# A change to a kernel

A Trainium2 kernel in raw Bass. Each change is traced through the code before it is run; then its result is given, and at the end why.

## The inputs

From the reference program:

~~~python
kernel_name = 'mk_seq_postln_d1_jaxref_r4_5ff5ba'
~~~

The reference program's inputs, by name, type and shape:

~~~text
L0_attn_x: float32 [4, 1024, 512]
L0_attn_wq: float32 [512, 512]
L0_attn_bq: float32 [512]
L0_attn_wk: float32 [512, 512]
L0_attn_bk: float32 [512]
L0_attn_wv: float32 [512, 512]
L0_attn_bv: float32 [512]
L0_attn_wo: float32 [512, 512]
L0_attn_bo: float32 [512]
L0_ffn_gate_w: float32 [8, 512]
L0_ffn_w_gate: float32 [8, 256, 512]
L0_ffn_w_up: float32 [8, 256, 512]
L0_ffn_w_down: float32 [8, 512, 256]
L0_ffn_sh_gate: float32 [512, 512]
L0_ffn_sh_up: float32 [512, 512]
L0_ffn_sh_down: float32 [512, 512]
L0_ffn_se_gate_w: float32 [1, 512]
~~~

## The kernel

This version passes the check below. Parts that the changes do not touch are left out, as marked.

~~~python
from contextlib import ExitStack
import concourse.bass as bass
from concourse import mybir
ALU = mybir.AluOpType
ACT = mybir.ActivationFunctionType
AX = mybir.AxisListType
F32 = mybir.dt.float32
F32R = mybir.dt.float32r
BF16 = mybir.dt.bfloat16
I32 = mybir.dt.int32
U32 = mybir.dt.uint32
P = 128
B, S, D = 4, 1024, 512
HEADS = 16
HD = D // HEADS
C = D // P
HG = P // HD
G = HEADS // HG
HALF = 512
NHALF = S // HALF
KT = S // P
EPS = 1e-5
STEPS = NHALF * KT
PROJ = 4
TILES = KT // NHALF
BLOCK_PRE = HG * TILES * NHALF
PRE = NHALF * BLOCK_PRE
SLOTS = 4
PROJ_FROM, PROJ_EVERY, PROJ_UNIT = 2, 3, 14
LOW_LATER = 2
ROW_SLOTS = (40, 63)
# ... lines 32 to 37 stand in the diff
TAIL_RING = 4
def side_plan(with_proj):
    plan = [[] for _ in range(STEPS * SLOTS)]
    room = sorted([*range(PRE_UNTIL), *PRE_TWICE])
    assert len(room) == PRE
    for u, slot in enumerate(room):
        plan[slot].append(("pre", u))
    if with_proj:
        for i in range(PROJ * C):
            slot = PROJ_FROM + PROJ_UNIT * (i // C) + PROJ_EVERY * (i % C)
            plan[slot].append(("proj", i))
            if i % C == C - 1:
                plan[slot + LOW_LATER].append(("low", i // C))
    for half, slot in enumerate(ROW_SLOTS):
        plan[slot].append(("row", half))
    place, count = {}, 0
    for slot in plan:
        for i, unit in enumerate(slot):
            place[unit] = count
            slot[i] = (*unit, count)
# ... lines 58 to 63 left out
def attention(nc, x, xT, wkqT, wvT, woT, bq, bk, bv, bo, x2, passed):
    inv_rows = nc.dram_tensor("inv_rows", (HG, HALF), F32, kind="Internal").ap()
    with ExitStack() as ctx:
        def sb(name, shape, dt=F32):
            return ctx.enter_context(nc.sbuf_tensor(name, shape, dt))
        def sem(name):
            return ctx.enter_context(nc.semaphore(name))
        ident = sb("ident", [P, P])
        ones = sb("ones", [P, HD])
        bkq = sb("bkq", [P, 2, G])
        bv_bc = sb("bv_bc", [P, D])
        bo_bc = sb("bo_bc", [P, D])
        stage = sb("stage", [P, 2, HALF])
        wkq_hi = sb("wkq_hi", [P, 2, C, P], F32R)
# ... lines 78 to 90 stand in the diff
        first_wv = ctx_sb[:, 0:2, :].rearrange("p g (a d) -> p (g a) d", d=D)
        def first_w(n):
            return ctx_sb[:, 2 + n, :].rearrange("p (s c o) -> p s c o", s=2, c=C)
        max_half = sb("max_half", [P, HG * KT, NHALF])
        max_q = sb("max_q", [P, HG * KT])
        max_row = sb("max_row", [HG * TILES, NHALF, P], F32R)
        x_nat = probs[:].rearrange("p a h d -> p (a h) d")
        assert 8 * HALF == KT * D
        res = sb("res", [P, 2, D])
        rsum, rinv = res[:, 0, :], res[:, 1, :]
        sum_few = sb("sum_few", [P, HALF // HD])
        inv_few = sb("inv_few", [P, HALF // HD])
# ... lines 103 to 109 left out
        ps_s = ctx.enter_context(nc.psum_tensor("ps_s", [P, RING, HALF], F32))
        ps_ctx = ctx.enter_context(nc.psum_tensor("ps_ctx", [P, HALF], F32))
        ps_sum = ctx.enter_context(nc.psum_tensor("ps_sum", [P, HALF], F32))
        ps_side = ctx.enter_context(nc.psum_tensor("ps_side", [P, TAIL_RING, HALF], F32))
        ps_proj = ps_side[:, SIDE_RING, :]
        const_in = sem("const_in")
        bias_in = sem("bias_in")
        passed_sp = sem("passed_sp")
# ... lines 118 to 120 left out
        w_split = sem("w_split")
# ... lines 122 to 129 left out
        proj_hi = sem("proj_hi")
        proj_free = sem("proj_free")
        stacked = [sem(f"stacked{h}") for h in range(HG)]
        max_made = sem("max_made")
        row_in = [sem(f"row_in{half}") for half in range(NHALF)]
        scores_ready = sem("scores_ready")
        probs_ready = sem("probs_ready")
        pv_done = sem("pv_done")
# ... lines 138 to 143 stand in the diff
        rinv_in = sem("rinv_in")
        ctx_done = sem("ctx_done")
        tail_ready = sem("tail_ready")
        tail_free = sem("tail_free")
# ... lines 148 to 151 left out
        var_made = sem("var_made")
        rstd_made = sem("rstd_made")
        x2_ready = sem("x2_ready")
        x2_out = [sem("x2_out0"), sem("x2_out1")]
# ... lines 156 to 163 stand in the diff
            return (m + 1) * SIDE
        def side_in(last, loc, slot):
            g, i = loc // STEPS, loc % STEPS * SLOTS + slot
            if last and g == G - 1:
                return []
            return (PLAN_LAST if last and g == G - 2 else PLAN)[i]
        def places(last, g):
            return PLACE_LAST if last and g == G - 2 else PLACE
        def prologue():
            chunks = [(t, c, None) for t in range(KT) for c in range(C)]
            units = [(0, 0, what) for slot in PLAN for what in slot]
            first = len(chunks) // 4
            yield from chunks[:first]
            done = first
            for i, unit in enumerate(units):
                yield unit
                while done < len(chunks) and (done - first) * len(units) <= i * (len(chunks) - first):
                    yield chunks[done]
                    done += 1
        @block.sync
        def _(sp):
            def load_w(b, n, g):
                for sel in range(2):
                    if g == 1:
                        sp.wait_ge(x_split, b * CHUNKS + 2 * CHUNKS)
                    else:
                        sp.wait_ge(w_split, 2 * n)
                    sp.dma_start(stage[:, sel, :].rearrange("p (c o) -> p c o", c=C), wkqT[g, :, sel]).then_inc(w_in[sel], 16)
            def load_x(b, n, pieces):
                for i in pieces:
                    c, half = i % C, i // C
                    if i < 2:
                        sp.wait_ge(w_split, 2 * n + i + 1)
                    else:
                        sp.wait_ge(x_split, b * CHUNKS + i - 1)
                    sp.sem_inc(passed_sp, 1)
# ... lines 200 to 219 stand in the diff
                    sp.dma_start(to[:, h, :].rearrange("a (j q) -> a j q", q=P).bitcast(F32),
                                 max_row[h * TILES:(h + 1) * TILES, half, :].bitcast(F32)).then_inc(row_in[half], 16)
            def row(m, g, half, last):
                sp.wait_ge(side_free, base_of(m) + places(last, g)[("row", half)] + 1)
                send_rows((g + 1) % 2, half)
            def invert(k, first=False):
                sp.wait_ge(sum_taken, k + 1)
                for h in range(HG):
                    sp.dma_start(sum_few[h * HD:(h + 1) * HD, :],
                                 rsum[h * HD:h * HD + 1, :].rearrange("a (p j) -> a p j", p=HD)).then_inc(few_in, 16)
                sp.wait_ge(inverted, k + 1)
                sp.sem_inc(passed_sp, 1)
                if not first:
                    sp.wait_ge(ctx_done, k)
                sp.dma_start(inv_rows.rearrange("h (p j) -> (h p) j", p=HD), inv_few[:]).then_inc(rows_out, 16)
                sp.wait_ge(rows_out, 16 * (k + 1))
                sp.sem_inc(passed_sp, 1)
                for h in range(HG):
                    sp.dma_start(rinv[h * HD:(h + 1) * HD, :],
                                 inv_rows[h].partition_broadcast(HD)).then_inc(rinv_in, 16)
            def body(b, m, g, last):
                if g:
                    invert((b * G + g) * NHALF - 1)
                if g == 0:
                    sp.wait_ge(x2_out[1], 16 * (b * (KT // 2) + 1))
                    sp.sem_inc(passed_sp, 1)
                invert((b * G + g) * NHALF, g == 0)
                if not (last and g == G - 1):
                    row(m, g, 0, last)
                if not (last and g > 0):
                    load_w(b, m + 3, (g + 3) % G)
                x_chunks = g == 1 and not last
# ... lines 252 to 267 stand in the diff
                                     "a (t p) d -> p (a t) d", p=P)).then_inc(xnat_in[i], 16)
                for t in range(KT):
                    store(b, t)
            def store(b, t):
# ... lines 272 to 274 left out
            for i in range(2):
                sp.sem_inc(x2_out[i], 16)
            sp.dma_start(first_w(0), wkqT[0]).then_inc(x_first[0], 16)
            for i in range(4):
                c, half = i % 2 * 2, i // 2
                sp.dma_start(x_nat[:, 2 * i:2 * i + 2, :],
                             xT[0, :, c:c + 2, half * HALF:(half + 1) * HALF]).then_inc(x_first[i], 16)
                if i == 1:
                    for sel, src in ((0, bk), (1, bq)):
# ... lines 284 to 290 stand in the diff
            load_w(-1, 2, 2)
            spread(1, 1)
            row(-1, -1, 1, False)
            with sp.Fori(0, B - 1) as b:
                for g in range(G):
                    body(b, b * G + g, g, False)
# ... lines 297 to 303 stand in the diff
        def _(pool):
            nc.gpsimd.memset(ident[:], 0.0).then_inc(const_set, 1)
            pool.wait_ge(const_set, 1)
            nc.gpsimd.affine_select(out=ident[:], in_=ident[:], compare_op=ALU.not_equal, fill=1.0, base=0,
                                    pattern=[[-1, P]], channel_multiplier=1).then_inc(const_set, 1)
            pool.wait_ge(const_set, 2)
            nc.gpsimd.memset(ones[:], 1.0).then_inc(const_set, 1)
            for i in range(2):
                pool.wait_ge(const_set, 3 + i)
                nc.gpsimd.memset(k_stack[i][3 * HD:3 * HD + 1, :, :].bitcast(F32), 1.0).then_inc(const_set, 1)
# ... lines 314 to 319 left out
                nc.gpsimd.tensor_tensor(lo, raw, hi.bitcast(F32), ALU.subtract).then_inc(done, 1)
            def split_w(n):
                for sel in range(2):
                    pool.wait_ge(w_in[sel], 16 * (n - 1))
# ... lines 324 to 331 stand in the diff
                    at = (slice(None), c, slice(half * HALF, (half + 1) * HALF))
                    split(x_hi[at], x_lo[at], stage[:, i % 2, :], x_high, b * CHUNKS + i + 1, x_split)
            def projected(n):
                pool.wait_ge(proj_ready, PROJ * (n + 1))
            def normalise(b, g, half):
                k = (b * G + g) * NHALF + half
                out = ctx_sb[:, g, half * HALF:(half + 1) * HALF]
                pool.wait_ge(rinv_in, 16 * HG * (k + 1))
                nc.gpsimd.tensor_tensor(out, out, rinv, ALU.mult).then_inc(ctx_done, 1)
            def add_bo(b):
                for t in range(KT + 1):
                    if t < KT:
                        pool.wait_ge(xnat_in[t // 2], 16 * (b + 1))
                        nc.gpsimd.tensor_tensor(x_nat[:, t, :], x_nat[:, t, :], bo_bc[:],
                                                ALU.add).then_inc(xbias, 1)
# ... lines 347 to 355 left out
            projected(0)
            nc.gpsimd.tensor_copy(wkq_hi[:], first_w(1)).then_inc(w_high, 2)
            pool.wait_ge(w_high, 4)
            nc.gpsimd.tensor_tensor(wkq_lo[:], first_w(1), wkq_hi[:].bitcast(F32), ALU.subtract).then_inc(w_split, 2)
# ... lines 360 to 375 stand in the diff
                batch(b, False)
            batch(B - 1, True)
        @block.tensor
        def _(pe):
            def three(out, terms, first, last):
                for i, (w, m) in enumerate(terms):
                    done = nc.tensor.matmul(out, w, m, start=first and i == 0, stop=last and i == 2)
                return done
            def piece(n, u, c, bank):
                sel, half = u // 2, u % 2
                wh, wl = wkq_hi[:, sel, c, :], wkq_lo[:, sel, c, :]
                xh = x_hi[:, c, half * HALF:(half + 1) * HALF]
                xl = x_lo[:, c, half * HALF:(half + 1) * HALF]
                done = three(bank, ((wh, xh), (wl, xh), (wh, xl)), c == 0, c == C - 1)
                if c == C - 1:
                    done.then_inc(proj_ready, 1)
            def side_unit(b, m, g, kind, u, place):
                at = base_of(m) + place
                bank = ps_side[:, (base_of(g) + place) % SIDE_RING, :]
                par = (g + 1) % 2
                if kind == "proj":
                    n, i, c = m + 2, u // C, u % C
                    if i == 0 and c == 0:
                        pe.wait_ge(w_split, 2 * n + 2)
                    if c == 0:
                        pe.wait_ge(proj_free, PROJ * n + i)
                    if g == 2 and i < NHALF:
                        pe.wait_ge(x_split, (b + 1) * CHUNKS + i * C + c + 1)
                    piece(n, i, c, ps_proj)
                elif kind == "pre":
                    qh, h, j, half = u // BLOCK_PRE, u // (TILES * NHALF) % HG, u // NHALF % TILES, u % NHALF
                    t = qh * TILES + j
                    if qh == 0 and j == 0 and half == 0:
                        pe.wait_ge(stacked[h], SPREAD * (m + 2))
                    if not (isinstance(at, int) and at < SIDE_RING):
                        pe.wait_ge(side_free, at - SIDE_RING + 1)
                    nc.tensor.matmul(bank, q_stack[par][0:3 * HD, h, t * P:(t + 1) * P],
                                     k_stack[par][0:3 * HD, h, half * HALF:(half + 1) * HALF],
                                     start=True, stop=True).then_inc(side_ready, 1)
                elif kind == "row":
                    pe.wait_ge(side_free, at - SIDE_RING + 1)
                    pe.wait_ge(max_made, NHALF * (m + 1) + u + 1)
                    nc.tensor.transpose(bank[0:HG * TILES, 0:P], max_q[:, u * HG * TILES:(u + 1) * HG * TILES],
                                        ident[:]).then_inc(side_ready, 1)
            def scores(b, loc, h):
                g, half, kt = loc // STEPS, loc // KT % NHALF, loc % KT
                par = g % 2
                if loc % KT == 0 and h == 0:
                    pe.wait_ge(row_in[half], 16 * HG * (b * G + g + 1))
                if loc * HG + h >= RING:
                    pe.wait_ge(probs_ready, b * HEADS_B + loc * HG + h - RING + 1)
# ... lines 427 to 447 stand in the diff
                for c in chunks:
                    xh, xl = x_hi[:, c, t * P:(t + 1) * P], x_lo[:, c, t * P:(t + 1) * P]
                    wh, wl = wv_hi[:, c, :], wv_lo[:, c, :]
# ... lines 451 to 460 stand in the diff
                for loc in range(BSTEPS):
                    g = loc // STEPS
                    for slot in range(SLOTS):
                        if loc + 1 < BSTEPS:
                            scores(b, loc + 1, slot)
                        if loc == 0 and slot == 0:
                            pe.wait_ge(tail_free, b * TAIL + KT)
# ... lines 468 to 475 stand in the diff
                if u >= 2:
                    pe.wait_ge(proj_free, u - 1)
                for c in range(C):
                    pe.wait_ge(x_split, u % 2 * C + c + 1)
                    piece(0, u, c, ps_side[:, u % 2, :])
            pe.wait_ge(wv_split, C)
            pe.wait_ge(const_set, 5)
            for t, c, what in prologue():
                if what is None:
# ... lines 485 to 491 stand in the diff
            with pe.Fori(0, B - 1) as b:
                batch(b, False)
# ... lines 494 to 503 stand in the diff
                    if t in (5, 6) and t - 5 + RING < HG:
# ... lines 505 to 514 stand in the diff
                sel, half = u // 2, u % 2
                act.wait_ge(proj_ready, PROJ * n + u + 1)
# ... lines 517 to 523 stand in the diff
                    high(m + 2, u // C, ps_proj, (g + 2) % G)
            def exps(b, loc, h):
# ... lines 526 to 531 stand in the diff
                                     ACT.Exp, scale=HD ** -0.5).then_inc(probs_ready, 1)
            def take(b, loc):
                k = b * G * NHALF + loc // KT
                g, half = loc // STEPS, loc // KT % NHALF
# ... lines 536 to 542 stand in the diff
                    act.wait_ge(x2_out[0], 16 * (b * (KT // 2) + 1))
                nc.scalar.activation(rsum, ps_sum[:], ACT.Identity).then_inc(sum_taken, 1)
            def norm(b, t):
                s = t % 2
                act.wait_ge(rstd_made, 2 * (b * KT + t + 1))
                nc.scalar.activation(res[:, s, :], res[:, s, :], ACT.Identity, bias=shift[:, s, :],
                                     scale=rstd[:, s, :]).then_inc(x2_ready, 1)
            def batch(b, last):
                for loc in range(BSTEPS):
                    g = loc // STEPS
                    for slot in range(SLOTS):
                        if loc + 1 < BSTEPS:
                            exps(b, loc + 1, slot)
                        for kind, u, place in side_in(last, loc, slot):
# ... lines 557 to 561 left out
            for i in range(CHUNKS):
                c, half = i % C, i // C
                act.wait_ge(x_first[i // 2], 32 if i < 2 else 16)
                nc.scalar.activation(x_hi[:, c, half * HALF:(half + 1) * HALF], x_nat[:, i, :],
                                     ACT.Copy).then_inc(x_high, 1)
            act.wait_ge(bias_in, 32)
            for u in range(PROJ):
                high(0, u, ps_side[:, u % 2, :], 0)
# ... lines 570 to 574 left out
            for h in range(HG):
                exps(0, 0, h)
            with act.Fori(0, B - 1) as b:
# ... lines 578 to 582 left out
            batch(B - 1, True)
            for t in range(KT):
                norm(B - 1, t)
        @block.vector
        def _(dve):
            def low(n, u, bank, g):
                sel, half = u // 2, slice(u % 2 * HALF, (u % 2 + 1) * HALF)
                dve.wait_ge(proj_hi, n * PROJ + u + 1)
# ... lines 591 to 598 stand in the diff
                bank = ps_side[:, (base_of(g) + place) % SIDE_RING, :]
                if kind == "low":
                    low(m + 2, u, ps_proj, (g + 2) % G)
                elif kind == "pre":
                    dve.wait_ge(side_ready, at + 1)
                    nc.vector.reduce_max(max_half[:, u // 2, u % 2:u % 2 + 1], bank, AX.X).then_inc(side_free, 1)
                    if u % BLOCK_PRE == BLOCK_PRE - 1:
                        n = HG * TILES
                        part = slice(u // BLOCK_PRE * n, (u // BLOCK_PRE + 1) * n)
                        dve.wait_ge(side_free, at + 1)
                        nc.vector.tensor_reduce(out=max_q[:, part], in_=max_half[:, part], axis=AX.X, op=ALU.max,
                                                negate=True).then_inc(max_made, 1)
                elif kind == "row":
                    dve.wait_ge(side_ready, at + 1)
                    if not (isinstance(m, int) and m < 0):
                        dve.wait_ge(row_in[u], 16 * HG * (m + 1))
                    nc.vector.tensor_copy(max_row[:, u, :], bank[0:HG * TILES, 0:P]).then_inc(side_free, 1)
            def invert(k, first=False):
                dve.wait_ge(few_in, 16 * HG * (k + 1))
# ... lines 618 to 629 stand in the diff
                                invert(k if half == 0 else k - NHALF, half == 0 and g == 0)
            def v_tile(u, t, bank):
                dve.wait_ge(tail_ready, u + 1)
                nc.vector.tensor_tensor(v_sb[:, t, :], bank, bv_bc[:], ALU.add).then_inc(tail_free, 1)
            def o_tile(u, b, t, bank):
                s = t % 2
                k = b * KT + t
                dve.wait_ge(tail_ready, u + 1)
                dve.wait_ge(xbias, k + 1)
                dve.wait_ge(x2_out[s], 16 * (b * (KT // 2) + t // 2 + 1))
                if t == 1:
                    dve.wait_ge(ctx_done, (b + 1) * G * NHALF)
                nc.vector.tensor_tensor(res[:, s, :], bank, x_nat[:, t, :], ALU.add).then_inc(tail_free, 1)
                dve.wait_ge(tail_free, u + 1)
                nc.vector.bn_stats(stats[:, s, :], res[:, s, :]).then_inc(ln_chain, 1)
                dve.wait_ge(const_in, CONSTS)
                dve.wait_ge(ln_chain, k + 1)
                nc.vector.bn_aggr(mv[:, s, :], stats[:, s, :]).then_inc(aggr_made, 1)
                dve.wait_ge(aggr_made, k + 1)
                nc.vector.tensor_scalar(minus_mean[:, s, :], mv[:, s, 0:1], -1.0, None, ALU.mult)
                nc.vector.tensor_scalar(var_eps[:, s, :], mv[:, s, 1:2], EPS, None, ALU.add).then_inc(var_made, 1)
            dve.wait_ge(w_high, 2)
            nc.vector.tensor_tensor(wkq_lo[:], first_w(0), wkq_hi[:].bitcast(F32), ALU.subtract).then_inc(w_split, 2)
            for i in range(CHUNKS):
                at = (slice(None), i % C, slice(i // C * HALF, (i // C + 1) * HALF))
                dve.wait_ge(x_high, i + 1)
                nc.vector.tensor_tensor(x_lo[at], x_nat[:, i, :], x_hi[at].bitcast(F32),
                                        ALU.subtract).then_inc(x_split, 1)
            dve.wait_ge(bias_in, 32)
            for u in range(PROJ):
                low(0, u, ps_side[:, u % 2, :], 0)
# ... lines 661 to 663 left out
            dve.wait_ge(const_in, CONSTS)
# ... lines 665 to 670 left out
            with dve.Fori(0, B - 1) as b:
                batch(b, False)
                for t in range(KT):
                    v_tile(b * TAIL + KT + t, t, ps_side[:, t % TAIL_RING, :])
                    if t == 2:
                        invert((b + 1) * G * NHALF - 1)
                for t in range(KT):
                    o_tile(b * TAIL + 2 * KT + t, b, t, ps_side[:, (KT + t) % TAIL_RING, :])
            b = B - 1
            batch(b, True)
            invert((b + 1) * G * NHALF - 1)
            for t in range(KT):
                o_tile(b * TAIL + KT + t, b, t, ps_side[:, t % TAIL_RING, :])
TOKENS = B * S
TT = TOKENS // P
# ... lines 686 to 693 left out
def in_groups(eng, group):
    last = TT // 4 - 1
# ... lines 696 to 700 left out
    group(last - 1, 0, False, False)
    group(last, 1, False, True)
def scores(nc, x2, shared, stage, rw, weights_hi_lo, route, sgate_all, ident):
    with ExitStack() as ctx:
        def sb(name, shape, dt=F32):
            return ctx.enter_context(nc.sbuf_tensor(name, shape, dt))
        def sem(name):
            return ctx.enter_context(nc.semaphore(name))
# ... lines 709 to 711 left out
        x_t = sb("x_r", [P, 4, D])
# ... lines 713 to 716 left out
        ps_t = ctx.enter_context(nc.psum_tensor("pr_t", [P, 4, D], F32))
# ... lines 718 to 731 left out
        def _(sp):
# ... lines 733 to 738 left out
            sp.dma_start(stage[:, 0], shared[0]).then_inc(st_in[0], 16)
# ... lines 740 to 742 left out
            for k in range(1, 3):
                sp.dma_start(stage[:, k], shared[k]).then_inc(st_in[k], 16)
# ... lines 745 to 749 left out
        def _(pool):
            nc.gpsimd.memset(rw_raw[:], 0.0).then_inc(rw_zero, 1)
            for i in range(3 * C):
# ... lines 753 to 755 left out
                nc.gpsimd.tensor_copy(hi, stage[:, k, c, :]).then_inc(st_high, 1)
                pool.wait_ge(st_high, i + 1)
                nc.gpsimd.tensor_tensor(lo, stage[:, k, c, :], hi.bitcast(F32), ALU.subtract).then_inc(st_split, 1)
        @block.tensor
        def _(pe):
# ... lines 761 to 769 left out
            def score(q, g):
# ... lines 771 to 774 left out
                for c in range(C):
                    xh, xl = xT_hi[:, g, c, :], xT_lo[:, g, c, :]
                    for i, (w, m) in enumerate(((rw_hi, xh), (rw_lo, xh), (rw_hi, xl))):
# ... lines 778 to 780 left out
            def back(q, g):
# ... lines 782 to 784 left out
                pe.sem_inc(passed, 1)
# ... lines 786 to 788 left out
            def group(q, g, first, last):
                if first:
                    for s in range(4):
                        turn(q, s)
                if not last:
                    for s in range(4):
                        turn(q + 1, s)
                if first:
                    pe.wait_ge(rw_split, 1)
                score(q, g)
                if not first:
                    back(q - 1, 1 - g)
                if last:
# ... lines 802 to 804 left out
        def _(act):
# ... lines 806 to 812 left out
            def group(q, g, first, last):
                if first:
                    high(q, g)
                if not last:
# ... lines 817 to 823 left out
        def _(dve):
# ... lines 825 to 841 left out
            def group(q, g, first, last):
                if first:
                    low(q, g)
                if not last:
                    low(q + 1, 1 - g)
                take(q, g)
                if not first:
                    read(q - 1)
                if last:
# ... lines 851 to 855 left out
            nc.vector.tensor_scalar(sgate_all[:], th[:], 0.5, 0.5, ALU.mult, ALU.add).then_inc(gate_done, 1)
COVER = 12
EXPERT_SLOTS = 16 * (NT // 4)
def combine_plan():
# ... lines 860 to 868 left out
    return steps, {t: q for q, (t, _) in enumerate(order)}
COMBINE_STEPS, COMBINE_AT = combine_plan()
def feed_forward(nc, x2, sgu_hi, sgu_lo, sd_hi, sd_lo, wgu, wd, base, y, gu_sb, wd_sb, route, sgate_all, weights, pos,
                 tile_expert, table, ident, out, passed):
    with ExitStack() as ctx:
        def sb(name, shape, dt=F32):
            return ctx.enter_context(nc.sbuf_tensor(name, shape, dt))
        def sem(name):
            return ctx.enter_context(nc.semaphore(name))
        def psum(name, shape):
            return ctx.enter_context(nc.psum_tensor(name, shape, F32))
        x_t = sb("x_t", [P, 4, D])
        xT_hi = sb("xT_hi", [P, 2, C, P], F32R)
        xT_lo = sb("xT_lo", [P, 2, C, P], F32R)
        act_g = sb("act_g", [P, 2, D])
        hid = sb("hid", [P, 2, D])
        hT_hi = sb("hT_hi", [P, 2, C, P], F32R)
        hT_lo = sb("hT_lo", [P, 2, C, P], F32R)
        out_t = sb("out_t", [P, 2, D])
        who_all = sb("who_all", [P, NT], I32)
        x_g = sb("x_g", [P, 4, D])
# ... lines 890 to 893 left out
        y_t = sb("y_t", [P, 4, D])
# ... lines 895 to 914 left out
        acc = gu_sb[:, 0:4, 2, :]
# ... lines 916 to 923 left out
        ps_t = psum("ps_t", [P, 2, D])
        ps_gu = psum("ps_gu", [P, 2, D])
        ps_hts = psum("ps_hts", [P, 2, D])
        ps_d = psum("ps_d", [P, 2, D])
# ... lines 928 to 1041 left out
        def _(pool):
# ... lines 1043 to 1057 left out
            pool.sem_inc(passed, 1)
# ... lines 1059 to 1064 left out
            pool.sem_inc(passed, 1)
            for t in range(NT):
                if t >= 4:
                    pool.wait_ge(et_ready, t - 3)
                    pool.sem_inc(passed, 1)
# ... lines 1070 to 1081 left out
            pool.sem_inc(passed, 1)
# ... lines 1083 to 1093 left out
        def _(pe):
# ... lines 1095 to 1105 left out
            def three(out, a, b, c, last_c):
                for i, (w, m) in enumerate(((a[0], b[0]), (a[1], b[0]), (a[0], b[1]))):
# ... lines 1108 to 1142 left out
            def expert_turn(t, s):
# ... lines 1144 to 1146 left out
                elif t == 0:
# ... lines 1148 to 1152 left out
            def expert_up(t, s, e):
# ... lines 1154 to 1156 left out
                elif t == 0:
# ... lines 1158 to 1163 left out
            def expert_turn_hidden(t, s):
# ... lines 1165 to 1167 left out
                elif t == 0:
# ... lines 1169 to 1173 left out
            def expert_down(t, s, e):
# ... lines 1175 to 1177 left out
                elif t == 0:
# ... lines 1179 to 1186 left out
            def step(t, first, last):
                if first:
                    turn(t)
                up(t)
                if not last:
                    turn(t + 1)
                if not first:
# ... lines 1194 to 1226 left out
        def _(act):
# ... lines 1228 to 1259 left out
            def norm(t):
# ... lines 1261 to 1263 left out
                nc.scalar.activation(res[:, s, :], res[:, s, :], ACT.Identity, bias=shift_by[:, s, :],
# ... lines 1265 to 1290 left out
        def _(dve):
# ... lines 1292 to 1309 left out
            def finish(t):
# ... lines 1311 to 1315 left out
                nc.vector.scalar_tensor_tensor(out=out_t[:, t % 2, :], in0=ps_d[:, t % 2, :], scalar=sgate_all[:, t:t + 1],
                                               in1=x_t[:, t % 4, :], op0=ALU.mult, op1=ALU.add).then_inc(base_done, 1)
# ... lines 1318 to 1338 left out
            def combine(t, stored):
# ... lines 1340 to 1346 left out
                nc.vector.scalar_tensor_tensor(out=acc[:, s, :], in0=y_g[:, s, 0, :], scalar=weights[:, 0, t:t + 1],
                                               in1=b_t[:, t % 4, :] if stored else out_t[:, t % 2, :],
                                               op0=ALU.mult, op1=ALU.add).then_inc(first_added, 1)
# ... lines 1350 to 1352 left out
                nc.vector.scalar_tensor_tensor(out=res[:, s, :], in0=y_g[:, s, 1, :], scalar=weights[:, 1, t:t + 1],
                                               in1=acc[:, s, :], op0=ALU.mult, op1=ALU.add).then_inc(added, 1)
# ... lines 1355 to 1360 left out
                nc.vector.tensor_scalar(var_eps[:, s, :], mv[:, s, 1:2], EPS, None, ALU.add).then_inc(var_made, 1)
# ... lines 1362 to 1369 left out
            def pick(scores, largest, chosen):
                link(v.tensor_reduce(out=largest[:], in_=scores, axis=AX.X, op=ALU.max))
                link(v.tensor_tensor(big[0], scores, over_experts(largest[:]), ALU.is_equal))
                link(v.scalar_tensor_tensor(out=big[0], in0=big[0], scalar=-float(E), in1=expert[:],
                                            op0=ALU.mult, op1=ALU.add))
                link(v.tensor_reduce(out=col[2][:], in_=big[0], axis=AX.X, op=ALU.min))
                link(v.tensor_scalar(col[2][:], col[2][:], float(E), None, ALU.add))
# ... lines 1377 to 1382 left out
            def second_choice():
                link(v.tensor_scalar(big[1], one[:, 0], -3.0e38, None, ALU.mult))
                link(v.tensor_scalar(big[2], one[:, 0], -3.0e38, 3.0e38, ALU.mult, ALU.add))
                link(v.tensor_tensor(big[1], big[1], big[2], ALU.add))
                link(v.tensor_tensor(big[1], route[:, :, 0:E], big[1], ALU.min))
                pick(big[1], col[1], one[:, 1])
                link(v.tensor_tensor(big[4], one[:, 0], one[:, 1], ALU.add))
# ... lines 1390 to 1392 left out
            def count():
                dve.wait_ge(exp_done, 1)
                link(v.tensor_scalar(col[6][:], col[4][:], 1.0, None, ALU.add))
# ... lines 1396 to 1399 left out
                src, dst = big[0], big[1]
                first = src
                step = 1
                bufs = [big[1], big[2]]
                while step < TT:
                    dst = bufs[0]
                    bufs.reverse()
                    link(v.tensor_tensor(dst[:, step:, :], src[:, step:, :], src[:, :TT - step, :], ALU.add))
                    link(v.tensor_copy(dst[:, :step, :], src[:, :step, :]))
                    src = dst
# ... lines 1410 to 1480 left out
def moe(nc, x2, shg, shu, shd, rw, wgu, wd, out, passed):
# ... lines 1482 to 1484 left out
    with ExitStack() as ctx:
# ... lines 1486 to 1500 left out
        gu_sb = ctx.enter_context(nc.sbuf_tensor("gu_sb", [P, E, C, 2 * H], F32))
        wd_sb = ctx.enter_context(nc.sbuf_tensor("wd_sb", [P, E, CH, D], F32))
# ... lines 1503 to 1506 left out
        stage = wd_sb[:].rearrange("p e c d -> p (e c) d")[:, 0:3 * C, :].rearrange("p (k c) d -> p k c d", k=3)
# ... lines 1508 to 1515 left out
def kernel(L0_attn_x, L0_attn_wq, L0_attn_bq, L0_attn_wk, L0_attn_bk, L0_attn_wv, L0_attn_bv, L0_attn_wo,
# ... lines 1517 to 1527 left out
    kq = np.stack([turned(L0_attn_wk), turned(L0_attn_wq)])
# ... lines 1529 to 1552 left out
~~~

## The check

Each version is built for the chip and then run in the instruction-level simulator with its race detector on. The run must end, and the outputs must be finite and agree with the reference within bounds. A version can fail by a data race, a semaphore race, a deadlock, NaN or inf, wrong values, a read of memory that it has not written, or a refusal by the build. The simulator fills memory that was never written with NaN and refuses most reads of bytes that still belong to an earlier tile. The race detector takes semaphore waits and drains, with what follows from them, as order. Queue order serves between TensorE's matmuls and transposes, except in the row-tile case below; on another engine it does not order a compute instruction's write after an earlier compute instruction's read, whatever the distance. It also counts as data races, when nothing orders them, two engines on one PSUM bank and 32-partition quadrant, reads included; two matmuls from different row tiles of one tiling mode into one bank and quadrant; and two Pool instructions in which different Q7 cores both read or both write the same 16 partitions, the cores being counted from each operand's start partition. A wait on an engine's compute instruction covers its earlier compute instructions. Most reads of SBUF or PSUM bytes last written under another tensor's name are refused, padding included.

## Change 1, to the kernel above

~~~diff
--- before.py
+++ after.py
@@ -32,6 +32,12 @@
 PRE_TWICE = (15, 31, 47)
 PRE_UNTIL = 61
 INVERT = (36, 24)
+FOLD = 2
+FOLD_DVE = 0
+NORM_AFTER, SPLIT_W_AFTER = (11, 9), 13
+X_AFTER = {(1, 15): (0, 1), (2, 1): (2, 3), (2, 3): (4, 5), (2, 5): (6, 7)}
+def folds(loc):
+    return loc // FOLD * (FOLD - 1) + max(loc % FOLD, 1)
 EXPS_BETWEEN = {3: (0, 1), 4: (2,), 5: (3,)}
 RING = 2
 SIDE_RING = 3
@@ -78,13 +84,15 @@
         wkq_lo = sb("wkq_lo", [P, 2, C, P], F32R)
         wv_hi = sb("wv_hi", [P, C, D], F32R)
         wv_lo = sb("wv_lo", [P, C, D], F32R)
-        wo = sb("wo", [P, C, D])
+        acc = sb("acc", [P, HG, HALF])
+        wo = acc
         x_hi = sb("x_hi", [P, C, S], F32R)
         x_lo = sb("x_lo", [P, C, S], F32R)
-        kq_hi = sb("kq_hi", [P, 2, S], F32R)
-        kq_lo = sb("kq_lo", [P, 2, S], F32R)
-        k_stack = [sb(f"k_stack{i}", [P, HG, S], F32R) for i in range(2)]
-        q_stack = [sb(f"q_stack{i}", [P, HG, S], F32R) for i in range(2)]
+        kq = sb("kq", [P, 4, S], F32R)
+        K_LO, K_HI, Q_HI, Q_LO = range(4)
+        HI, LO = (K_HI, Q_HI), (K_LO, Q_LO)
+        kq_stack = [sb(f"kq_stack{i}", [P, 2, HG, S], F32R) for i in range(2)]
+        k_stack, q_stack = [[stack[:, sel] for stack in kq_stack] for sel in range(2)]
         v_sb = sb("v_sb", [P, KT, D])
         probs = sb("probs", [P, 2, HG, HALF])
         ctx_sb = sb("ctx_sb", [P, G, S])
@@ -138,6 +146,10 @@
         ctx_made = sem("ctx_made")
         ctx_taken = sem("ctx_taken")
         sum_taken = sem("sum_taken")
+        sum_done = sem("sum_done")
+        folded = sem("folded")
+        folded_dve = sem("folded_dve")
+        wo_in = sem("wo_in")
         few_in = sem("few_in")
         inverted = sem("inverted")
         rows_out = sem("rows_out")
@@ -156,8 +168,11 @@
         block = ctx.enter_context(nc.Block())
         BSTEPS = G * STEPS
         HEADS_B = HG * BSTEPS
-        SPREAD = 16 * 6
-        CONSTS = 16 * 3
+        SPREAD = 16 * 3
+        CONSTS = 16 * 2
+        SUMS = BSTEPS // FOLD
+        FOLDS = SUMS * (FOLD - 1)
+        FOLD_POOL = HG - FOLD_DVE
         TAIL = 2 * KT
         CHUNKS = C * NHALF
         def base_of(m):
@@ -200,20 +215,16 @@
                     sp.dma_start(stage[:, i % 2, :],
                                  xT[bass.ds(b, 1), :, c, half * HALF:(half + 1) * HALF].rearrange(
                                      "a p t -> (a p) t")).then_inc(x_in[i % 2], 16)
-            def spread(n, par, m=None, between=()):
+            def spread(n, par, m=None):
                 sp.wait_ge(proj_free, PROJ * (n + 1))
                 sp.sem_inc(passed_sp, 1)
                 for h in range(HG):
                     if m is not None:
                         sp.wait_ge(scores_ready, HG * (STEPS * (m + 1) - 1) + h + 1)
                         sp.sem_inc(passed_sp, 1)
-                    for sel, dst, parts in ((0, k_stack[par], (kq_hi, kq_lo, kq_hi)),
-                                            (1, q_stack[par], (kq_hi, kq_hi, kq_lo))):
-                        for r, part in enumerate(parts):
-                            sp.dma_start(dst[r * HD:(r + 1) * HD, h, :].bitcast(F32),
-                                         part[h * HD:(h + 1) * HD, sel, :].bitcast(F32)).then_inc(stacked[h], 16)
-                    for chunk in between[h:h + 1]:
-                        chunk()
+                    for r, parts in enumerate((slice(K_HI, Q_HI + 1), slice(K_LO, Q_HI + 1, 2), slice(K_HI, Q_LO + 1, 2))):
+                        sp.dma_start(kq_stack[par][r * HD:(r + 1) * HD, :, h, :].bitcast(F32),
+                                     kq[h * HD:(h + 1) * HD, parts, :].bitcast(F32)).then_inc(stacked[h], 16)
             def send_rows(par, half):
                 to = q_stack[par][3 * HD:3 * HD + 1, :, half * HALF:(half + 1) * HALF]
                 for h in range(HG):
@@ -252,16 +263,22 @@
                 if x_chunks:
                     load_x(b + 1, m + 3, range(2))
                 if not (last and g >= G - 2):
-                    spread(m + 2, g % 2, m, [
-                        lambda i=i: load_x(b + 1, m + 3, [i]) for i in range(2, 2 + HG)] if x_chunks else ())
+                    spread(m + 2, g % 2, m)
+                if x_chunks:
+                    load_x(b + 1, m + 3, range(2, 4))
                 if not (last and g == G - 1):
                     row(m, g, 1, last)
                 if x_chunks:
-                    load_x(b + 1, m + 3, range(2 + HG, CHUNKS))
-            def tail(b):
+                    load_x(b + 1, m + 3, range(4, CHUNKS))
+                if last and g == 1:
+                    sp.wait_ge(w_split, 2 * B * G)
+                    sp.dma_start(stage[:], woT[:, 0:2, :]).then_inc(wo_in, 16)
+            def tail(b, last=False):
+                sp.wait_ge(sum_done, (b + 1) * SUMS)
+                sp.sem_inc(passed_sp, 1)
+                first = 2 if last else 0
+                sp.dma_start(wo[:, first:C, :], woT[:, first:C, :]).then_inc(wo_in, 16)
                 invert((b + 1) * G * NHALF - 1)
-                sp.wait_ge(pv_done, (b + 1) * BSTEPS)
-                sp.sem_inc(passed_sp, 1)
                 for i in range(KT // 2):
                     sp.dma_start(x_nat[:, 2 * i:2 * i + 2, :],
                                  x[bass.ds(b, 1), 2 * i * P:(2 * i + 2) * P, :].rearrange(
@@ -284,7 +301,7 @@
                         sp.dma_start(bkq[:, sel, :], src).then_inc(bias_in, 16)
             sp.dma_start(first_wv, wvT).then_inc(wv_in, 16)
             sp.dma_start(first_w(1), wkqT[1]).then_inc(wv_in, 16)
-            for t, src in ((bv_bc[:], bv.partition_broadcast(P)), (bo_bc[:], bo.partition_broadcast(P)), (wo[:], woT)):
+            for t, src in ((bv_bc[:], bv.partition_broadcast(P)), (bo_bc[:], bo.partition_broadcast(P))):
                 sp.dma_start(t, src).then_inc(const_in, 16)
             spread(0, 0)
             row(-1, -1, 0, False)
@@ -297,7 +314,7 @@
                 tail(b)
             for g in range(G):
                 body(B - 1, (B - 1) * G + g, g, True)
-            tail(B - 1)
+            tail(B - 1, True)
             for i in range(2):
                 sp.wait_ge(x2_out[i], 16 * (B * KT // 2 + 1))
         @block.gpsimd
@@ -324,8 +341,8 @@
                     pool.sem_inc(passed, 1)
                     split(wkq_hi[:, sel], wkq_lo[:, sel], stage[:, sel, :].rearrange("p (c o) -> p c o", c=C),
                           w_high, 2 * n + sel + 1, w_split)
-            def split_x(b):
-                for i in range(CHUNKS):
+            def split_x(b, chunks):
+                for i in chunks:
                     c, half = i % C, i // C
                     pool.wait_ge(x_in[i % 2], 16 * ((b - 1) * (CHUNKS // 2) + i // 2 + 1))
                     pool.sem_inc(passed, 1)
@@ -360,16 +377,32 @@
             projected(1)
             split_w(2)
             pool.wait_ge(const_in, CONSTS)
+            def fold(b, loc):
+                i, j = loc // FOLD, loc % FOLD
+                for h in range(FOLD_POOL):
+                    pool.wait_ge(probs_ready, b * HEADS_B + HG * loc + h + 1)
+                    if j == 1 and i and h == 0:
+                        pool.wait_ge(sum_done, b * SUMS + i)
+                    if j == 1 and i == 0 and h == 0:
+                        pool.wait_ge(tail_free, b * TAIL + KT)
+                    if j > 1:
+                        pool.wait_ge(folded, (b * FOLDS + folds(loc) - 2) * FOLD_POOL + h + 1)
+                    nc.gpsimd.tensor_tensor(acc[:, h, :], probs[:, (loc - 1) % 2, h, :] if j == 1 else acc[:, h, :],
+                                            probs[:, loc % 2, h, :], ALU.add).then_inc(folded, 1)
             def batch(b, last):
-                for g in range(G):
-                    if g:
+                for loc in range(BSTEPS):
+                    g, at = loc // STEPS, loc % STEPS
+                    if loc % FOLD:
+                        fold(b, loc)
+                    if at == NORM_AFTER[1] and g:
                         normalise(b, g - 1, 1)
-                    normalise(b, g, 0)
-                    if not (last and g > 0):
+                    if at == NORM_AFTER[0]:
+                        normalise(b, g, 0)
+                    if at == SPLIT_W_AFTER and not (last and g > 0):
                         projected(b * G + g + 2)
                         split_w(b * G + g + 3)
-                    if g == 1 and not last:
-                        split_x(b + 1)
+                    if (g, at) in X_AFTER and not last:
+                        split_x(b + 1, X_AFTER[g, at])
                 normalise(b, G - 1, 1)
                 add_bo(b)
             with pool.Fori(0, B - 1) as b:
@@ -427,21 +460,27 @@
                 nc.tensor.matmul(ps_s[:, (loc * HG + h) % RING, :], k_stack[par][0:3 * HD + 1, h, kt * P:(kt + 1) * P],
                                  q_stack[par][0:3 * HD + 1, h, half * HALF:(half + 1) * HALF],
                                  start=True, stop=True).then_inc(scores_ready, 1)
-            def weighted(b, loc, is_sum):
-                g, half, kt = loc // STEPS, loc // KT % NHALF, loc % KT
-                out = ps_sum if is_sum else ps_ctx
-                if not is_sum:
-                    pe.wait_ge(probs_ready, b * HEADS_B + HG * (loc + 1))
+            def weighted(b, loc):
+                g, kt = loc // STEPS, loc % KT
+                pe.wait_ge(probs_ready, b * HEADS_B + HG * (loc + 1))
                 if kt == 0 and loc:
-                    pe.wait_ge(sum_taken if is_sum else ctx_taken, b * G * NHALF + loc // KT)
+                    pe.wait_ge(ctx_taken, b * G * NHALF + loc // KT)
                 for h in range(HG):
-                    lhsT = ones[:] if is_sum else v_sb[:, kt, (g * HG + h) * HD:(g * HG + h + 1) * HD]
-                    done = nc.tensor.matmul(out[h * HD:(h + 1) * HD, :], lhsT, probs[:, loc % 2, h, :],
-                                            start=kt == 0, stop=kt == KT - 1)
-                if is_sum:
-                    done.then_inc(pv_done, 1)
-                elif kt == KT - 1:
-                    done.then_inc(ctx_made, 1)
+                    done = nc.tensor.matmul(ps_ctx[h * HD:(h + 1) * HD, :],
+                                            v_sb[:, kt, (g * HG + h) * HD:(g * HG + h + 1) * HD],
+                                            probs[:, loc % 2, h, :], start=kt == 0, stop=kt == KT - 1)
+                done.then_inc(pv_done, 1)
+            def row_sums(b, loc):
+                kt = loc % KT
+                pe.wait_ge(folded, (b * FOLDS + folds(loc)) * FOLD_POOL)
+                if FOLD_DVE:
+                    pe.wait_ge(folded_dve, (b * FOLDS + folds(loc)) * FOLD_DVE)
+                if kt == FOLD - 1 and loc >= KT:
+                    pe.wait_ge(sum_taken, b * G * NHALF + loc // KT)
+                for h in range(HG):
+                    done = nc.tensor.matmul(ps_sum[h * HD:(h + 1) * HD, :], ones[:], acc[:, h, :],
+                                            start=kt == FOLD - 1, stop=kt == KT - 1)
+                done.then_inc(sum_done, 1)
             def v_tile(u, t, bank, ring, chunks=range(C)):
                 if not (isinstance(u, int) and u < ring) and 0 in chunks:
                     pe.wait_ge(tail_free, u - ring + 1)
@@ -451,10 +490,10 @@
                     done = three(bank, ((xh, wh), (xl, wh), (xh, wl)), c == 0, c == C - 1)
                 if C - 1 in chunks:
                     done.then_inc(tail_ready, 1)
-            def o_tile(u, t, bank):
+            def o_tile(u, t, bank, parts):
                 pe.wait_ge(tail_free, u - TAIL_RING + 1)
                 for g in range(G):
-                    done = nc.tensor.matmul(bank, ctx_sb[:, g, t * P:(t + 1) * P], wo[:, g, :],
+                    done = nc.tensor.matmul(bank, ctx_sb[:, g, t * P:(t + 1) * P], parts[g],
                                             start=g == 0, stop=g == G - 1)
                 done.then_inc(tail_ready, 1)
             def batch(b, last):
@@ -468,8 +507,9 @@
                         for kind, u, place in side_in(last, loc, slot):
                             side_unit(b, b * G + g, g, kind, u, place)
                         if slot == SLOTS - 1:
-                            weighted(b, loc, False)
-                            weighted(b, loc, True)
+                            weighted(b, loc)
+                            if loc % FOLD == FOLD - 1:
+                                row_sums(b, loc)
             for i in range(2):
                 pe.wait_ge(w_split, 2)
             for u in range(PROJ):
@@ -485,7 +525,6 @@
                     v_tile(t, t, ps_s[:, t % RING, :], RING, [c])
                 else:
                     side_unit(-1, -1, -1, *what)
-            pe.wait_ge(const_in, CONSTS)
             pe.wait_ge(tail_free, KT)
             for h in range(HG):
                 scores(0, 0, h)
@@ -494,10 +533,12 @@
                 pe.wait_ge(side_free, base_of(b * G + G))
                 for t in range(KT):
                     v_tile(b * TAIL + KT + t, t, ps_side[:, t % TAIL_RING, :], TAIL_RING)
+                pe.wait_ge(wo_in, 16 * (b + 1))
                 for t in range(KT):
                     if t % (KT // NHALF) == 0:
                         pe.wait_ge(ctx_done, (b + 1) * G * NHALF - (t == 0))
-                    o_tile(b * TAIL + 2 * KT + t, t, ps_side[:, (KT + t) % TAIL_RING, :])
+                    o_tile(b * TAIL + 2 * KT + t, t, ps_side[:, (KT + t) % TAIL_RING, :],
+                           [wo[:, g, :] for g in range(G)])
                     if t == 4:
                         for h in range(RING):
                             scores(b + 1, 0, h)
@@ -505,10 +546,12 @@
                         scores(b + 1, 0, t - 5 + RING)
             b = B - 1
             batch(b, True)
+            pe.wait_ge(wo_in, 16 * (B + 1))
             for t in range(KT):
                 if t % (KT // NHALF) == 0:
                     pe.wait_ge(ctx_done, (b + 1) * G * NHALF - (t == 0))
-                o_tile(b * TAIL + KT + t, t, ps_side[:, t % TAIL_RING, :])
+                o_tile(b * TAIL + KT + t, t, ps_side[:, t % TAIL_RING, :],
+                       [stage[:, 0, :], stage[:, 1, :], wo[:, 2, :], wo[:, 3, :]])
         @block.scalar
         def _(act):
             def high(n, u, bank, g):
@@ -517,7 +560,7 @@
                 if not (isinstance(n, int) and n == 0):
                     for s in stacked:
                         act.wait_ge(s, SPREAD * n)
-                nc.scalar.activation(kq_hi[:, sel, half * HALF:(half + 1) * HALF], bank, ACT.Identity,
+                nc.scalar.activation(kq[:, HI[sel], half * HALF:(half + 1) * HALF], bank, ACT.Identity,
                                      bias=bkq[:, sel, g:g + 1]).then_inc(proj_hi, 1)
             def side_unit(m, g, kind, u, place):
                 if kind == "proj" and u % C == C - 1:
@@ -526,6 +569,10 @@
                 act.wait_ge(scores_ready, b * HEADS_B + HG * loc + h + 1)
                 if loc >= 2:
                     act.wait_ge(pv_done, b * BSTEPS + loc - 1)
+                    if h < FOLD_POOL:
+                        act.wait_ge(folded, (b * FOLDS + folds(loc - 2) - 1) * FOLD_POOL + h + 1)
+                    else:
+                        act.wait_ge(folded_dve, (b * FOLDS + folds(loc - 2) - 1) * FOLD_DVE + h - FOLD_POOL + 1)
                 elif h == 0:
                     act.wait_ge(tail_free, b * TAIL + KT // 2 * (loc + 1))
                 nc.scalar.activation(probs[:, loc % 2, h, :], ps_s[:, (loc * HG + h) % RING, :],
@@ -536,7 +583,7 @@
                 act.wait_ge(ctx_made, k + 1)
                 nc.scalar.activation(ctx_sb[:, g, half * HALF:(half + 1) * HALF], ps_ctx[:],
                                      ACT.Identity).then_inc(ctx_taken, 1)
-                act.wait_ge(pv_done, b * BSTEPS + loc + 1)
+                act.wait_ge(sum_done, b * SUMS + (loc + 1) // FOLD)
                 if loc >= KT:
                     act.wait_ge(few_in, 16 * HG * k)
                 else:
@@ -591,8 +638,8 @@
                 if not (isinstance(n, int) and n == 0):
                     for s in stacked:
                         dve.wait_ge(s, SPREAD * n)
-                nc.vector.scalar_tensor_tensor(out=kq_lo[:, sel, half], in0=bank, scalar=bkq[:, sel, g:g + 1],
-                                               in1=kq_hi[:, sel, half].bitcast(F32), op0=ALU.add,
+                nc.vector.scalar_tensor_tensor(out=kq[:, LO[sel], half], in0=bank, scalar=bkq[:, sel, g:g + 1],
+                                               in1=kq[:, HI[sel], half].bitcast(F32), op0=ALU.add,
                                                op1=ALU.subtract).then_inc(proj_free, 1)
             def side_unit(m, g, kind, u, place):
                 at = base_of(m) + place
@@ -618,12 +665,26 @@
                 if not first:
                     dve.wait_ge(rows_out, 16 * k)
                 nc.vector.reciprocal(inv_few[:], sum_few[:]).then_inc(inverted, 1)
+            def fold(b, loc):
+                i, j = loc // FOLD, loc % FOLD
+                for h in range(FOLD_POOL, HG):
+                    dve.wait_ge(probs_ready, b * HEADS_B + HG * loc + h + 1)
+                    if j == 1 and i and h == FOLD_POOL:
+                        dve.wait_ge(sum_done, b * SUMS + i)
+                    if j == 1 and i == 0 and h == FOLD_POOL:
+                        dve.wait_ge(tail_free, b * TAIL + KT)
+                    if j > 1:
+                        dve.wait_ge(folded_dve, (b * FOLDS + folds(loc) - 2) * FOLD_DVE + h - FOLD_POOL + 1)
+                    nc.vector.tensor_tensor(acc[:, h, :], probs[:, (loc - 1) % 2, h, :] if j == 1 else acc[:, h, :],
+                                            probs[:, loc % 2, h, :], ALU.add).then_inc(folded_dve, 1)
             def batch(b, last):
                 for loc in range(BSTEPS):
                     g = loc // STEPS
                     for slot in range(SLOTS):
                         for kind, u, place in side_in(last, loc, slot):
                             side_unit(b * G + g, g, kind, u, place)
+                        if slot == 1 and loc % FOLD:
+                            fold(b, loc)
                         for half, at in enumerate(INVERT):
                             k = (b * G + g) * NHALF + half
                             if loc % STEPS * SLOTS + slot == at and (g or half == 0):
~~~

### Trace

**Step 1. The hunks in order.**
- Constants: `FOLD = 2`, `FOLD_DVE = 0`, `NORM_AFTER`, `X_AFTER`, and `folds(loc)`.
- Buffers: `wo` becomes an alias of a new `acc` [P, 4, 512]. `kq_hi`/`kq_lo` merge into `kq` [P, 4, S]. The stacks become views of `kq_stack` [P, 2, HG, S].
- Semaphores: `sum_done`, `folded`, `folded_dve`, `wo_in` are added. `SPREAD` goes from 96 to 48 and `CONSTS` from 48 to 32. `SUMS`, `FOLDS`, `FOLD_POOL` are new.
- SP: `spread` issues three DMAs per head. `load_x` is reordered, `wo` is loaded in the tail, and on the last batch half of it goes into `stage`.
- Pool: `split_x` takes chunks; new `fold`; `batch` walks `loc`.
- PE: `weighted` is rewritten without `is_sum`; `row_sums` is new; `o_tile` takes `parts`; a `const_in` wait goes and `wo_in` waits come.
- ACT: `high` writes `kq`; `exps` waits on `folded`; `take` waits on `sum_done` in place of `pv_done`.
- DVE: `low` writes `kq`; an empty-range `fold` is added.

**Step 2. Stack contents.** The layout is `K_LO, K_HI, Q_HI, Q_LO = range(4)`. Block r=0 takes `slice(1, 3)`, which is K_HI, Q_HI. Block r=1 takes `slice(0, 3, 2)`, which is K_LO, Q_HI. Block r=2 takes `slice(1, 4, 2)`, which is K_HI, Q_LO. The removed code had k = (hi, lo, hi) and q = (hi, hi, lo), so the pairing is unchanged. Source and destination are both [32, 2, 1024], and each head gets 3 DMAs of 16, which equals `SPREAD = 16 * 3`. The waits `act.wait_ge(s, SPREAD * n)` and `pe.wait_ge(stacked[h], SPREAD * (m + 2))` scale with it.

**Step 3. Constants and space.** Only two sources remain on `const_in`, matching 32. The PE wait removed before the prologue's `scores` guarded `wo`, which now has `pe.wait_ge(wo_in, 16 * (b + 1))`. `ones` is covered by `pe.wait_ge(const_set, 5)`. `acc` has the bytes of the old `wo`, and `kq` and `kq_stack` have those of what they replace. There is no growth.

**Step 4. Fold counts.** For odd loc, `folds(loc)` is loc//2 + 1: loc 1 gives 1, loc 31 gives 16, loc 63 gives 32. Pool adds four to `folded` per fold, so loc 1 reaches 4 and `row_sums(0, 1)` waits for 4. In batch b, loc 63 waits for (32b + 32)·4, which equals what has been made.

Can ACT overwrite `probs` before Pool has read it? `exps(0, 2, h)` waits `folded` at (folds(0) − 1)·4 + h + 1 = h + 1, made by the fold at loc 1, head h. `exps(0, 3, h)` gets the same value, and that fold reads both slots. `pv_done` ≥ loc − 1 covers the PE read as well. The write after read is ordered by a semaphore.

**Step 5. `acc` reuse.** The fold at loc 3 has i = 1 and waits `sum_done` ≥ 1, made by `row_sums(1)`. For i = 0 of batch 1, `tail_free` ≥ 16 + 8 = 24 covers v tiles 0–15 and o tiles 16–23, the readers of `wo`. SP refills `wo` only after `sum_done` ≥ (b + 1)·32. All operands of the Pool add are SBUF fp32 starting at partition 0, so each core keeps its own partitions.

**Step 6. Pool order as a cause of blocking.** In group 1, load of chunk 2 needs chunk 0 split, which Pool does at (1, 15) after the fold at loc 31. That fold needs probs of loc 31, whose scores are issued at loc 30. Chunks 6 and 7 are split at (2, 5), after the fold at loc 37. PE needs chunk 6 at slot 22 (loc 37) and chunk 7 at slot 25 (loc 38), and the fold at 37 needs only scores issued at loc 36. `normalise(b, g, 0)` at step 11 needs the inversion DVE makes at slot 36, step 9. No cycle arises here. The writes to `x_hi` at (1, 15) follow `projected(b * G + 3)` at step 13, so group 3's projections have read x.

**Step 7. The rewritten `weighted` and its signals.** The old body ended with two increments: on the sum pass `done.then_inc(pv_done, 1)`, and on the context pass `elif kt == KT - 1: done.then_inc(ctx_made, 1)`. The new body ends with one line, `done.then_inc(pv_done, 1)`, for every kt. `row_sums` ends with `done.then_inc(sum_done, 1)`. Neither touches `ctx_made`.

Who still waits on it? `take` keeps, as a context line of the diff, `act.wait_ge(ctx_made, k + 1)`. Does anything else raise it? `ctx_made = sem("ctx_made")` is still declared, but no printed line other than the removed one increments it. In the passing code the removed line gave exactly one increment per half, which is exactly what k + 1 counts. A second source in a left-out line would have broken that count's meaning.

**Step 8. Following it.** At the first half of batch 0, k = 0 and `take(0, 7)` waits `ctx_made` ≥ 1. PE runs `weighted(0, 7)` with kt = 7 and raises `pv_done` to 8; `ctx_made` stays 0. ACT therefore stops in `take`. The call to `take` is in the left-out lines of ACT's `batch`, but `sum_taken` and `ctx_taken` are made only there.

PE at loc 8 has kt = 0 and waits `ctx_taken` ≥ 1, which never comes. SP's `invert(0, True)` waits `sum_taken` ≥ 1. Pool's `normalise(0, 0, 0)` at step 11 waits `rinv_in` ≥ 64. DVE's `invert` at slot 36 waits `few_in` ≥ 64. Every engine stops, on every schedule.

**Step 9. Remaining places.** In the last batch `stage` takes half of `wo` after `w_split` ≥ 2·B·G, so the weight halves have been read, and PE waits `wo_in` ≥ 16·(B + 1) = 80: three from the loop, one early and one late, five DMAs. That agrees. The two last-batch DMAs share one semaphore, but the wait is for the full total. The tail's removed `pv_done` wait bears on the `x_nat` loads over `probs`: the last `sum_done` comes from PE after `weighted(63)`, and a wait on it covers PE's earlier matmuls. All of this lies beyond the stop.

**Step 10. Weighing.** The fold, the aliasing of `wo` and the new layout hold up in the prefix that runs. The lost `ctx_made` increment is certain and is met at the end of the first eight steps of batch 0. Nothing printed before that point shows a race or a refusal. The forecast is a hang with ACT waiting on `ctx_made`.

Verdict before the run: it deadlocks (chance of passing: 3 in 100).

### Result

The version deadlocked.

~~~text
DeadlockException: Deadlock detected!
simulate(): machine quiescent with 9 timeline(s) still parked — deadlock:
  The program has branches, so an instruction said to be still to come may never run.
  Core 0: ACT is stuck at I-7817 (Activation, kernel.py:584): ctx_made (Sem135) is 0 and must be >= 1. Nothing found on this core adds to it.
  Core 0: PL is stuck at I-1032 (RegisterAlu, just before kernel.py:390): probs_ready (Sem133) is 36 and must be >= 37. ACT I-7543 (Activation, kernel.py:578) adds 1 on each pass of its loop, and ACT is stuck in that loop at I-7817; 507 more instructions would add to it.
  Core 0: SP is stuck at I-125 (DMACopy, kernel.py:239): sum_taken (Sem137) is 0 and must be >= 1. ACT I-7826 (Activation, kernel.py:591) would add 1, but comes 3 instructions after I-7817, where ACT is stuck; 15 more instructions would add to it.
  Core 0: DVE is stuck at I-11352 (TensorReduce, kernel.py:651): side_ready (Sem120) is 102 and must be >= 103. PE I-2635 (Matmult, kernel.py:445) adds 1 on each pass of its loop, and PE is stuck in that loop at I-3037; 461 more instructions would add to it.
  Core 0: PE is stuck at I-3037 (Matmult, kernel.py:460): probs_ready (Sem133) is 36 and must be >= 37. ACT I-7543 (Activation, kernel.py:578) adds 1 on each pass of 
~~~

## Trying a fix

Steps 7 and 8 found it: ACT's I-7817 needs `ctx_made` ≥ 1, and nothing adds to it. A repair must tell `take` that `weighted` has finished. `pv_done` already signals that at every loc, so `take` can wait on it, and no matmul needs a second increment.

~~~diff
--- before.py
+++ after.py
@@ -581,5 +581,5 @@
                 k = b * G * NHALF + loc // KT
                 g, half = loc // STEPS, loc // KT % NHALF
-                act.wait_ge(ctx_made, k + 1)
+                act.wait_ge(pv_done, b * BSTEPS + loc + 1)
                 nc.scalar.activation(ctx_sb[:, g, half * HALF:(half + 1) * HALF], ps_ctx[:],
                                      ACT.Identity).then_inc(ctx_taken, 1)
~~~

`weighted(b, loc)` brings `pv_done` to b * BSTEPS + loc + 1, 8 at the first take, and its last matmul follows the whole context accumulation. Later increments come from PE after the counted ones, so they do not race with the wait. `ctx_made` stays declared but unused in the printed lines. The main risk is a race or stall in the folds, `wo` reload or tail, which the early stop hid; their printed counts agree. Chance of passing: 86 in 100.

The patched version passed the check.

The pass confirms that the lost signal was the only fault the check met: folds, `wo` reload and tail ran to the end in the simulator, though the patched version was not run on a chip. The patch cures the fault. At kt = 7 the `pv_done` increment sits on the last context matmul, so no order is added and no overlap or part of the change is given up. The declaration of `ctx_made` merely stays behind unused.

## Why change 1 failed

The deciding rule comes from the code and the message: a wait needs an increment that can reach its count. Before the change, the branch `elif kt == KT - 1:` supplied one per half, on the last context matmul. A chip would hang too (not run); the Trainium skill's page on debugging hangs names unsatisfiable semaphore waits as a usual cause.

The trace in hindsight. The forecast of the trace was right, and by the real cause. Step 7 decided it with the lost increment, and step 8 with ACT stopped in `take(0, 7)`.

Step 8 is false on where three engines stop.
- "PE at loc 8 has kt = 0 and waits `ctx_taken` ≥ 1": PE stops earlier, in `scores(0, 9, 2)`, on `probs_ready` 37 (4·9 + 2 − 2 + 1), and does not reach `weighted(0, 8)`.
- "Pool's `normalise(0, 0, 0)` at step 11 waits `rinv_in` ≥ 64": Pool stops at the fold of loc 9, head 0, on `probs_ready` 37.
- "DVE's `invert` at slot 36 waits `few_in` ≥ 64": DVE stops in a `pre` unit, on `side_ready` 103.

The SP stop is right. Step 8 relied on the left-out call to `take`, and step 7 on no unseen increment; the message settles both. No second fault was named, and the pass of the patched version shows none.

To carry over. When a rewritten function merges branches that each raised a different semaphore, list every removed increment and search the untouched code for waits on it, on all engines.
